# A change to a kernel

A Trainium2 kernel in raw Bass. Each change is traced through the code before it is run; then its result is given, and at the end why.

## The inputs

From the reference program:

~~~python
kernel_name = 'mk_gnn_preln_d2_gnn_r32_0f3869'
~~~

The reference program's inputs, by name, type and shape:

~~~text
x: float32 [3125, 64]
src: int32 [53125]
dst: int32 [53125]
edge_attr_16: float32 [53125, 16]
L0_gnn_W0: float32 [64, 64]
L0_gnn_b0: float32 [64]
L0_gnn_W1: float32 [64, 64]
L0_gnn_b1: float32 [64]
L0_gnn_W2: float32 [64, 64]
L0_gnn_b2: float32 [64]
L1_gnn_W_att1: float32 [144, 144]
L1_gnn_b_att1: float32 [144]
L1_gnn_W_att2: float32 [1, 144]
L1_gnn_b_att2: float32 [1]
L1_gnn_W_lin: float32 [64, 64]
L1_gnn_b_lin: float32 [64]
L1_gnn_W_ih: float32 [192, 64]
L1_gnn_b_ih: float32 [192]
L1_gnn_W_hh: float32 [192, 64]
L1_gnn_b_hh: float32 [192]
~~~

## The kernel

This version passes the check below. Parts that the changes do not touch are left out, as marked.

~~~python
import concourse.bass as bass
from concourse import mybir
from contextlib import ExitStack
F32 = mybir.dt.float32
BF16 = mybir.dt.bfloat16
F16 = mybir.dt.float16
I32 = mybir.dt.int32
ALU = mybir.AluOpType
ACT = mybir.ActivationFunctionType
AX = mybir.AxisListType
P = 128
N, D, ED, E = 3125, 64, 16, 53125
H1 = 2 * D + ED
NB = -(-N // P)
# ... lines 15 to 18 left out
T = -(-E // P)
LAST_P = E // T
# ... lines 21 to 33 left out
HW = H1 + 1
# ... lines 35 to 38 left out
class Chain:
    def __init__(self, eng, sem, base=0):
        self.eng, self.sem, self.base, self.n = eng, sem, base, 0
    def link(self, ins):
        self.n += 1
        ins.then_inc(self.sem, 1)
        self.eng.wait_ge(self.sem, self.base + self.n)
# ... lines 46 to 49 left out
def run_steps(eng, count, lag, unroll, step, head=None):
# ... lines 51 to 56 left out
    if loops:
        with eng.Fori(0, loops) as r:
# ... lines 59 to 64 left out
def known(i):
    return isinstance(i, int)
def gnn_kernel(nc, x, src, dst, attr, w_gcn, b_gcn, w_att1t, b_att1, w_att2, b_att2, w_lint, b_lin,
# ... lines 68 to 71 left out
    with ExitStack() as ctx:
        def sb(name, shape, dt=F32):
            return ctx.enter_context(nc.sbuf_tensor(name, shape, dt))
        keep = dict(
            ident=sb("ident", [P, P]), identb=sb("identb", [P, P], BF16),
# ... lines 77 to 91 left out
def ln_centre(nc, ch, xin, tmp, st):
    ch.link(nc.vector.tensor_reduce(st[:, 0, :], xin, AX.X, ALU.add))
    ch.link(nc.vector.tensor_scalar(st[:, 0, :], st[:, 0, :], 1.0 / D, None, ALU.mult))
    ch.link(nc.vector.tensor_tensor(tmp, xin, st[:, 0, :].unsqueeze(2).to_broadcast([P, NB, D]), ALU.subtract))
# ... lines 96 to 99 left out
def ln_scale(nc, v, ch, tmp, sq, st, std_ready, hout):
    v.wait_ge(std_ready, 1)
    ch.link(nc.vector.reciprocal(st[:, 3, :], st[:, 2, :]))
    ch.link(nc.vector.tensor_tensor(sq, tmp, st[:, 3, :].unsqueeze(2).to_broadcast([P, NB, D]), ALU.mult))
    ch.link(nc.vector.tensor_scalar(hout, sq, 0.0, None, ALU.max))
def rank_and_scatter(nc, ctx, keep, x, src, dst, attr, w_gcn, b_gcn, eye, upper, table, dbg):
    def sb(name, shape, dt=F32):
        return ctx.enter_context(nc.sbuf_tensor(name, shape, dt))
    def sem(name):
        return ctx.enter_context(nc.semaphore(name))
    UN = 16
    HALF = UN // 2
# ... lines 112 to 122 left out
    with ExitStack() as c1:
        def sb1(name, shape, dt=F32):
            return c1.enter_context(nc.sbuf_tensor(name, shape, dt))
        def sem1(name):
            return c1.enter_context(nc.semaphore(name))
# ... lines 128 to 145 left out
        ps_before = c1.enter_context(nc.psum_tensor("ps_before", [P, NB], F32))
        ps_total = c1.enter_context(nc.psum_tensor("ps_total", [P, NB], F32))
        ps_rank = c1.enter_context(nc.psum_tensor("ps_rank", [P, T], F32))
# ... lines 149 to 163 left out
        def edge_parts(dst_tile, dram, per):
# ... lines 165 to 168 left out
            rest = dram[LAST_P * T:E] if len(dram.shape) == 1 else dram[LAST_P * T:E, :]
            rest = rest.unsqueeze(0)
            return [(dst_tile[0:main], full[0:main]), (dst_tile[main:LAST_P], full[main:LAST_P]),
                    (dst_tile[LAST_P:P, 0:LAST_E], rest)]
        with nc.Block() as block:
# ... lines 174 to 188 left out
            def _(act):
                act.dma_start(keep["ident"][:], eye).then_inc(loaded_const, 16)
# ... lines 191 to 199 left out
                nc.scalar.activation(keep["identb"][:], keep["ident"][:], ACT.Copy).then_inc(copied, 1)
                nc.scalar.activation(ident16[:], keep["ident"][:], ACT.Copy).then_inc(copied, 1)
# ... lines 202 to 281 left out
    copied_ring = sem("ring_copied")
    gated = sem("gated")
    scattered = [sem(f"scattered{k}") for k in range(2)]
    split, lo_hots, lo_counted, deg_ready, root_ready, dsteps = (
        sem(x) for x in ("attr_split", "lo_hots", "lo_counted", "inv_deg_ready", "root_ready", "deg_vsteps"))
    rest = sb("attr_rest", [P, HALF, ED])
# ... lines 288 to 291 left out
    ps_bin = ctx.enter_context(nc.psum_tensor("ps_pair_bin", [1, 2, HG], F32))
    var_ready, std_ready, bins_found, bins_turned = (sem(x) for x in ("var_ready", "std_ready", "bins_found", "bins_turned"))
    lo_hot = sb("dst_lo_hot", [P, 2, HALF, P], BF16)
    ideg = sb("inv_deg", [P, NB])
    ps_deg = ctx.enter_context(nc.psum_tensor("ps_deg", [P, NB], F32))
    LOOPS = T // UN
    with nc.Block() as block:
        @block.vector
        def _(v):
            def half(i, k):
                t0 = i * UN + k * HALF
                if not known(i) or i >= 1:
# ... lines 304 to 306 left out
                a = attr_in[:, bass.ds(t0, HALF), :]
                p0, p1, p2, p0_again = (bf[:, :, b, :] for b in range(4))
                nc.vector.tensor_copy(ring_i[:, k, :], row_i[:, bass.ds(t0, HALF)])
                nc.vector.tensor_copy(ring[:, k, :, 0], dst_f[:, bass.ds(t0, HALF)])
                nc.vector.tensor_copy(ring[:, k, :, 1], lo_f[:, bass.ds(t0, HALF)])
                nc.vector.tensor_copy(p0_again, a)
                ch.link(nc.vector.tensor_copy(p0, a))
                ch.link(nc.vector.tensor_tensor(rest[:], a, p0, ALU.subtract))
                ch.link(nc.vector.tensor_copy(p1, rest[:]))
                nc.vector.tensor_tensor(p2, rest[:], p1, ALU.subtract).then_inc(copied_ring, 1)
                if not known(i) or i >= 1:
                    v.wait_ge(lo_counted, i * 2 + k - 1)
                for t in range(HALF):
                    nc.vector.tensor_scalar(bin_hot[:, k, t, :], keep["iota"][:, 0:NB], dst_bin[:, bass.ds(t0 + t, 1)], None, ALU.is_equal)
                    last = nc.vector.tensor_scalar(lo_hot[:, k, t, :], keep["iota"][:, 0:P], dst_lo[:, bass.ds(t0 + t, 1)], None, ALU.is_equal)
# ... lines 322 to 330 left out
            ch.link(nc.vector.tensor_tensor(ended[:], pair_no[:].unsqueeze(2).to_broadcast([P, 2, NB]),
                                            endp[:].unsqueeze(1).to_broadcast([P, 2, NB]), ALU.is_ge))
# ... lines 333 to 343 left out
            ch.link(nc.vector.tensor_tensor(h[:], h[:], keep["dinv"][:, 0:NB].unsqueeze(2).to_broadcast([P, NB, D]), ALU.mult))
# ... lines 345 to 351 left out
        def _(pe):
            def half(i, k):
                pe.wait_ge(lo_hots, i * 2 + k + 1)
                for t in range(HALF):
                    first = known(i) and i + k + t == 0
# ... lines 357 to 365 left out
            for k in range(2):
                last = nc.tensor.matmul(ps_bin[0:1, k, :], pair_bin[0:HG, k:k + 1], keep["ident"][0:HG, 0:HG], start=True, stop=True)
            last.then_inc(bins_turned, 1)
        @block.gpsimd
        def _(pool):
            def half(i, k):
                if not known(i) or 2 * i + k > 0:
# ... lines 373 to 375 left out
                for j in range(HALF):
                    pool.indirect_dma_start(table[:, :], bass.IndirectOffsetOnAxis(ap=ring_i[:, k, j:j + 1], axis=0),
# ... lines 378 to 394 left out
class Loads:
    def __init__(self, eng, name, top, count):
        self.eng, self.top = eng, top
        self.regs = [eng.alloc_register(f"{name}{k}") for k in range(count)]
    def __call__(self, row, at):
        self.eng.load(self.regs, row[0:1, bass.ds(at, len(self.regs))])
        return [self.eng.snap(r, min_val=0, max_val=self.top) for r in self.regs]
LEAD = 4
def adjacency_and_gcn(nc, ctx, keep, table, dbg):
    def sb(name, shape, dt=F32):
        return ctx.enter_context(nc.sbuf_tensor(name, shape, dt))
# ... lines 406 to 413 left out
    with ExitStack() as c1:
        def sb1(name, shape, dt=F32):
            return c1.enter_context(nc.sbuf_tensor(name, shape, dt))
        def sem1(name):
            return c1.enter_context(nc.semaphore(name))
# ... lines 419 to 427 left out
        ps_t = c1.enter_context(nc.psum_tensor("ps_extremes", [P, 4, P], F32))
        ps_row = c1.enter_context(nc.psum_tensor("ps_rows", [1, 4, HG], F32))
        ps_w = c1.enter_context(nc.psum_tensor("ps_window", [P, NG], F32))
        CH = 4
        TC = TT // CH
# ... lines 433 to 439 left out
        with nc.Block() as block:
# ... lines 441 to 453 left out
            def _(pe):
                pe.wait_ge(to_pe, 1)
                for q in range(4):
                    last = nc.tensor.transpose(ps_t[0:HG, q, :], ext[:, q // 2, (q % 2) * HG:(q % 2 + 1) * HG], keep["ident"][:])
                last.then_inc(from_pe, 1)
                pe.wait_ge(to_pe, 2)
                for q in range(4):
                    last = nc.tensor.matmul(ps_row[0:1, q, :], mm[0:HG, q:q + 1], keep["ident"][0:HG, 0:HG], start=True, stop=True)
# ... lines 462 to 465 left out
            def _(v):
# ... lines 467 to 470 left out
                for k in range(CH):
                    v.wait_ge(loaded[k], 16)
                    gs = slice(k * TC // 2, (k + 1) * TC // 2)
                    ch.link(nc.vector.tensor_copy(dst_s[:, gs, :], rec2[:, gs, :, 0]))
                    ch.link(nc.vector.tensor_copy(lo_s[:, gs, :], rec2[:, gs, :, 1]))
# ... lines 476 to 483 left out
                nc.vector.tensor_reduce(mm[0:HG, 0:2], ps_t[0:HG, 0:2, :], AX.X, ALU.min)
                nc.vector.tensor_reduce(mm[0:HG, 2:4], ps_t[0:HG, 2:4, :], AX.X, ALU.max).then_inc(to_pe, 1)
# ... lines 486 to 498 left out
                ch.link(nc.vector.tensor_tensor(rel_s[:], dst_s[:], ps_w[:].unsqueeze(2).to_broadcast([P, NG, 2]), ALU.subtract))
    with ExitStack() as c2:
        def sb2(name, shape, dt=F32):
            return c2.enter_context(nc.sbuf_tensor(name, shape, dt))
        def sem2(name):
            return c2.enter_context(nc.semaphore(name))
        R = 4
        src_hot = sb2("src_hot", [P, R, 2, P], BF16)
        dst_hot = sb2("dst_hot", [P, R, 2, WIN], BF16)
        apart = sb2("src_apart", [P, R, 2, P], F16)
        far = sb2("far_dst", [P, NG, 2])
        far2 = sb2("far_mask", [P, NG, 2])
        ps = [c2.enter_context(nc.psum_tensor(f"ps_counts{k}", [P, WIN], F32)) for k in range(R)]
# ... lines 512 to 521 left out
        with nc.Block() as block:
            @block.scalar
            def _(act):
                def one(i, u, live):
                    if live(0):
                        for j in range(2):
                            last = nc.scalar.activation(apart[:, u % R, j, :], keep["iota"][:, 0:P], ACT.Abs,
                                                        bias=lo_s[:, bass.ds(i, 1), j], scale=-1.0)
                        last.then_inc(apart_ready, 1)
                    if live(1):
                        act.wait_ge(apart_ready, i)
                        if not known(i) or i > R:
                            act.wait_ge(counted, i - R)
                        nc.scalar.activation(src_hot[:, (u - 1) % R, :, :], apart[:, (u - 1) % R, :, :], ACT.Relu, bias=1.0, scale=-1.0).then_inc(src_hots, 1)
                run_steps(act, NG, 1, 8, one)
            @block.vector
            def _(v):
# ... lines 539 to 541 left out
                ch.link(nc.vector.tensor_copy(diag, keep["identb"][:].unsqueeze(1).to_broadcast([P, NB - 1, P])))
# ... lines 543 to 545 left out
                def one(i, u, live):
                    if u == 0:
                        at[0] = load(win_i, i + LEAD - 2)
                    if live(0):
                        if not known(i) or i >= R:
                            v.wait_ge(counted, i - R + 1)
                        for j in range(2):
                            last = nc.vector.tensor_scalar(dst_hot[:, u % R, j, :], keep["iota"][:], rel_s[:, bass.ds(i, 1), j], None, ALU.is_equal)
                        last.then_inc(dst_hots, 1)
                    if live(2):
                        v.wait_ge(counted, i - 1)
                        if not known(i) or i >= 3:
                            v.wait_ge(added, i - 2)
                        win = adj[:, bass.ds(at[0][u], WIN)]
                        nc.vector.tensor_tensor(win, win, ps[(u - 2) % R][:], ALU.add).then_inc(added, 1)
# ... lines 561 to 563 left out
            def _(pe):
                def one(i, u, live):
                    if live(0):
                        pe.wait_ge(src_hots, i + 1)
                        pe.wait_ge(dst_hots, i + 1)
                        if not known(i) or i >= R:
                            pe.wait_ge(added, i - R + 1)
                        count(u % R).then_inc(counted, 1)
                run_steps(pe, NG, 0, 8, one)
        with nc.Block() as block:
            @block.vector
            def _(v):
                ch = Chain(v, vsteps, 2)
                wide = v.value_load(flag_i[0:1, 0:1], min_val=0, max_val=1)
                with v.If(wide != 0):
# ... lines 579 to 582 left out
                    with v.Fori(0, 7) as k:
                        with v.Fori(0, NG) as g:
                            v.load(load, bin_i[0:1, bass.ds(g + LEAD, 1)])
                            col = v.snap(load, min_val=0, max_val=(NB - 1) * AC)
                            for j in range(2):
                                nc.vector.tensor_scalar(src_hot[:, 0, j, :], keep["iota"][:, 0:P], lo_s[:, bass.ds(g, 1), j], None, ALU.is_equal)
                                last = nc.vector.tensor_scalar(dst_hot[:, 0, j, :], keep["iota"][:], far[:, bass.ds(g, 1), j], None, ALU.is_equal)
                            last.then_inc(far_hots, 1)
                            v.wait_ge(far_counted, k * NG + g + 1)
                            win = adj[:, bass.ds(col + k * WIN, WIN)]
# ... lines 593 to 616 left out
    if "x1" in dbg:
        with nc.semaphore("dbg_x1") as s, nc.Block() as block:
# ... lines 619 to 622 left out
def gcn_layers(nc, ctx, keep, adj):
    def sb(name, shape, dt=F32):
        return ctx.enter_context(nc.sbuf_tensor(name, shape, dt))
    def sem(name):
        return ctx.enter_context(nc.semaphore(name))
    def psum(name, shape):
        return [ctx.enter_context(nc.psum_tensor(f"{name}{k}", shape, F32)) for k in range(2)]
# ... lines 630 to 636 left out
    ps_agg, ps_t, ps_o = psum("ps_agg", [P, 3, D]), psum("ps_aggt", [P, P]), psum("ps_out", [P, D])
    first_ready, parts_ready, gathered, summed, turned, turned_c, multiplied, finished, vsteps, ends, weights_ready = (
        sem(x) for x in ("first_ready", "parts_ready", "agg_gathered", "agg_summed", "agg_turned", "agg_turned_c", "multiplied",
                         "tile_finished", "layer_vsteps", "layer_ends", "layer_weights"))
    with nc.Block() as block:
        @block.tensor
        def _(pe):
            with pe.Fori(0, 3) as layer:
                pe.wait_ge(first_ready, layer + 1)
                for m in range(NB + 2):
# ... lines 647 to 656 left out
                    if 1 <= m <= NB:
                        pe.wait_ge(summed, layer * NB + m)
                        if m >= 3:
                            pe.wait_ge(turned_c, layer * NB + (m - 2))
                        nc.tensor.transpose(ps_t[1 - u][:], agg[:, 1 - u, :], keep["ident"][:]).then_inc(turned, 1)
                    if m >= 2:
                        pe.wait_ge(turned_c, layer * NB + (m - 1))
# ... lines 664 to 669 left out
        def _(act):
            with act.Fori(0, 3) as layer:
                for m in range(NB):
                    act.wait_ge(turned, layer * NB + (m + 1))
                    if m >= 2:
                        act.wait_ge(multiplied, layer * NB + (m - 1))
                    nc.scalar.activation(agg_t[:, m % 2, :], ps_t[m % 2][0:D, :], ACT.Copy).then_inc(turned_c, 1)
        @block.vector
        def _(v):
# ... lines 679 to 687 left out
            with v.Fori(0, 3) as layer:
                nc.vector.tensor_scalar(w_now[:], keep["wg"][:, bass.ds(layer, 1), :], 1.0, None, ALU.mult).then_inc(weights_ready, 1)
                for m in range(NB + 2):
                    u = m % 2
                    if m < NB:
                        v.wait_ge(gathered, layer * NB + (m + 1))
                        if m >= 2:
                            v.wait_ge(turned, layer * NB + (m - 1))
# ... lines 696 to 698 left out
                    if m >= 2:
# ... lines 700 to 706 left out
                        ch.link(nc.vector.scalar_tensor_tensor(r, ps_o[u][:].unsqueeze(1), dinv, keep["bg"][:, bass.ds(layer, 1), :], ALU.mult, ALU.add))
# ... lines 708 to 718 left out
class Bins:
    def __init__(self, eng, count):
        self.eng = eng
        self.regs = [eng.alloc_register(f"bin{k}") for k in range(count)]
    def __call__(self, row, at):
        self.eng.load(self.regs, row[0:1, bass.ds(at, len(self.regs))])
        return [self.eng.snap(r, min_val=0, max_val=NB - 1) for r in self.regs]
def attention(nc, ctx, keep, table, qtable, w_att1t, b_att1, w_att2, b_att2, w_lint, b_lin,
              w_iht, b_ih, w_hht, b_hh, part_mask, out, dbg):
    def sb(name, shape, dt=F32):
        return ctx.enter_context(nc.sbuf_tensor(name, shape, dt))
# ... lines 730 to 733 left out
    w_hh = sb("w_hh_sb", [D + 1, 3 * D])
    acc = sb("acc", [P, NB, D + 1])
    with ExitStack() as c1:
        node_tables(nc, c1, keep, p3, gi, acc, w_edge, w2, w_hh, qtable, w_att1t, b_att1, w_att2, b_att2,
# ... lines 738 to 740 left out
    with ExitStack() as c3:
        gru(nc, c3, keep, gi, w_hh, acc, out)
def node_tables(nc, ctx, keep, p3, gi, acc, w_edge, w2, w_hh, qtable, w_att1t, b_att1, w_att2, b_att2,
                w_lint, b_lin, w_iht, b_ih, w_hht, b_hh, part_mask):
    def sb(name, shape, dt=F32):
        return ctx.enter_context(nc.sbuf_tensor(name, shape, dt))
    def sem(name):
        return ctx.enter_context(nc.semaphore(name))
# ... lines 749 to 755 left out
    rest = sb("p_rest", [P, 2, HW])
    we, we_r, we_p, mask = sb("w_edge_f", [P, HW]), sb("w_edge_rest", [P, HW]), sb("w_edge_p", [P, 3, HW], BF16), sb("part_mask_sb", [P, 3])
    ps_t = [ctx.enter_context(nc.psum_tensor(f"ps_ht{k}", [P, P], F32)) for k in range(2)]
    ps_a = [ctx.enter_context(nc.psum_tensor(f"ps_source{k}", [P, HW], F32)) for k in range(2)]
    ps_q = [ctx.enter_context(nc.psum_tensor(f"ps_target{k}", [P, 3 * D + QL], F32)) for k in range(2)]
    weights, zeroed, normed, var_r, std_r, vsteps = (
        sem(x) for x in ("node_weights", "node_zeroed", "node_normed", "var_ready2", "std_ready2", "node_vsteps"))
    tiled, turned, turned_c, made, kept_a, kept_p, stored = (
        sem(x) for x in ("tiled", "h_turned_ready", "h_turned_copied", "made", "kept_act", "kept_parts", "stored"))
    loads = [(w_node[0:D, A1:A1 + H1], w_att1t[0:D, :]), (w_node[0:D, G1:G1 + 3 * D], w_iht),
             (w_node[0:D, Q1:Q1 + H1], w_att1t[D + ED:H1, :]), (w_node[0:D, L1:L1 + D], w_lint),
             (w_node[D:D + 1, A1:A1 + H1], b_att1.unsqueeze(0)),
             (w_node[D:D + 1, G1:G1 + 3 * D], b_ih.unsqueeze(0)),
             (w_node[D:D + 1, L1:L1 + D], b_lin.unsqueeze(0)),
# ... lines 770 to 772 left out
             (w_hh[0:D, :], w_hht), (w_hh[D:D + 1, :], b_hh.unsqueeze(0))]
# ... lines 774 to 776 left out
    with nc.Block() as block:
# ... lines 778 to 793 left out
        def _(act):
# ... lines 795 to 798 left out
            def one(i, u, live):
                if live(0):
                    if not known(i) or i >= 2:
                        act.wait_ge(turned, i - 1)
                    nc.scalar.activation(tile[:, u:u + 1, 0:D], keep["h"][:, bass.ds(i, 1), :], ACT.Copy).then_inc(tiled, 1)
                if live(1):
                    act.wait_ge(turned, i)
                    if not known(i) or i >= 3:
                        act.wait_ge(made, i - 2)
                    nc.scalar.activation(h_t[0:D, 1 - u, :], ps_t[1 - u][0:D, :], ACT.Copy).then_inc(turned_c, 1)
                if live(2):
                    m = i - 2
                    act.wait_ge(made, i - 1)
                    nc.scalar.activation(gi[:, bass.ds(m, 1), :], ps_q[u][:, 0:3 * D].unsqueeze(1), ACT.Copy)
                    nc.scalar.activation(ql[:, bass.ds(m, 1), :], ps_q[u][:, 3 * D:].unsqueeze(1), ACT.Copy).then_inc(kept_a, 1)
            run_steps(act, NB, 2, 2, one)
        @block.tensor
        def _(pe):
            pe.wait_ge(weights, 16 * NW)
            pe.wait_ge(zeroed, 2)
            def one(i, u, live):
                if live(0):
                    pe.wait_ge(tiled, i + 1)
                    if not known(i) or i >= 2:
                        pe.wait_ge(turned_c, i - 1)
                    nc.tensor.transpose(ps_t[u][:], tile[:, u, :], keep["ident"][:]).then_inc(turned, 1)
                if live(1):
                    pe.wait_ge(turned_c, i)
                    if not known(i) or i >= 3:
# ... lines 828 to 831 left out
                    nc.tensor.matmul(ps_q[v][:], h_t[:, v, :], w_node[:, HW:L1 + D], start=True, stop=True).then_inc(made, 1)
            run_steps(pe, NB, 1, 2, one)
        @block.vector
        def _(v):
# ... lines 836 to 854 left out
            def one(i, u, live):
                if live(0):
                    v.wait_ge(made, i + 1)
                    ch.base, ch.n = before + i * 3, 0
                    part = [p3[:, bass.ds(i, 1), k, :] for k in range(3)]
                    r = rest[:, u:u + 1, :]
                    ps = ps_a[u][:].unsqueeze(1)
# ... lines 862 to 867 left out
def edge_attention(nc, ctx, keep, p3, w_edge, w2, acc, table, qtable):
    def sb(name, shape, dt=F32):
        return ctx.enter_context(nc.sbuf_tensor(name, shape, dt))
    def sem(name):
        return ctx.enter_context(nc.semaphore(name))
    def psum(name, shape, dt=F32, n=2):
        return [ctx.enter_context(nc.psum_tensor(f"{name}{k}", shape, dt)) for k in range(n)]
    U = 16
    R = 8
# ... lines 877 to 883 left out
    hot = sb("hot", [P, R, 2, P], BF16)
    neg = sb("neg", [P, 4, 2, P], BF16)
    turn = sb("turn", [P, R, 4, P], BF16)
# ... lines 887 to 889 left out
    by_src = sb("by_src", [P, R, 2, P])
# ... lines 891 to 894 left out
    rise = sb("top_rise", [P, R])
# ... lines 896 to 904 left out
    ready, setup, idx_ready, gated = (sem(x) for x in ("att_ready", "att_setup", "idx_ready", "gated2"))
    rec_in = [sem(f"rec_in{k}") for k in range(U // GR)]
    gathered = [sem(f"gathered{k}") for k in range(U)]
    (hots, turned, turned_c, negated, hidden, added, scored, laid, by_source, topped, top_back,
     shifts, weighed, aggregated, summed) = (
        sem(x) for x in ("hots2", "turned2", "turned_c2", "negated", "hidden", "hid_added", "scored", "laid", "by_source",
                         "topped", "top_back", "shifts", "weighed", "aggregated", "summed2"))
    c_top = sem("c_top")
    def done(eng, sem, i, back):
        if not known(i) or i >= back:
            eng.wait_ge(sem, i - back + 1)
    tview = table[0:TRASH, :].rearrange("(p t) c -> p t c", t=TT)
    with nc.Block() as block:
        @block.sync
        def _(sp):
            def one(i, u, live):
                if u % GR == 0:
                    if not known(i) or i >= U:
                        sp.wait_ge(turned, i - U + GR)
                        sp.wait_ge(hots, i - U + GR)
                    sp.dma_start(rec[:, 2 * u:2 * (u + GR), :], tview[:, bass.ds(i * 2, 2 * GR), :]).then_inc(rec_in[u // GR], 16)
# ... lines 926 to 929 left out
        def _(pool):
            pool.wait_ge(ready, 1)
            def one(i, u, live):
# ... lines 933 to 936 left out
                for t in (2 * u, 2 * u + 1):
                    pool.indirect_dma_start(rows[:, t, :], None, qtable[:, :],
                                            bass.IndirectOffsetOnAxis(ap=idx[:, t:t + 1], axis=0)).then_inc(gathered[u], 16)
            run_steps(pool, NG, 0, U, one, head=U)
        @block.tensor
        def _(pe):
# ... lines 943 to 945 left out
            def one(i, u, live):
                if u == 0:
                    at[0] = bins(bin_i, i + AHEAD - 2)
                if live(1):
                    w = (u - 1) % R
                    done(pe, hots, i, 1)
                    done(pe, turned_c, i, 3)
# ... lines 953 to 957 left out
                    last.then_inc(turned, 1)
                if live(2):
                    w = (u - 2) % R
                    done(pe, turned_c, i, 2)
# ... lines 962 to 964 left out
                    for j in range(2):
                        for k in SPLIT3:
                            nc.tensor.matmul(ps_hid[w % 2][:, j, :], turn[:, w, j, :], p3[:, bass.ds(at[0][u], 1), k, :],
                                             start=(k == 0), stop=False)
                        last = nc.tensor.matmul(ps_hid[w % 2][:, j, :], turn[:, w, 2 + j, :], w_edge[:], start=False, stop=True)
                    last.then_inc(hidden, 1)
                if live(4):
                    w = (u - 4) % R
                    done(pe, laid, i, 4)
                    done(pe, topped, i, 6)
                    for j in range(2):
                        last = nc.tensor.transpose(ps_src[w % 2][:, j, :], by_src[:, w, j, :], keep["ident"][:])
                    last.then_inc(by_source, 1)
                if live(6):
                    w = (u - 6) % R
                    done(pe, topped, i, 6)
                    done(pe, shifts, i, 7)
                    for j in range(2):
                        for k in range(2):
                            last = nc.tensor.matmul(ps_top[:, j:j + 1], turn[:, w, j, :], parts[:, w % 4, k:k + 1],
# ... lines 985 to 996 left out
        def _(act):
            act.wait_ge(ready, 1)
            def one(i, u, live):
                if live(8):
                    w = (u - 8) % R
# ... lines 1002 to 1007 left out
                if live(1):
                    w = (u - 1) % R
                    done(act, turned, i, 1)
                    done(act, top_back, i, 9)
                    nc.scalar.activation(turn[:, w, :, :], ps_turn[w % 2][:], ACT.Copy).then_inc(turned_c, 1)
                if live(3):
                    w = (u - 3) % R
# ... lines 1015 to 1022 left out
                if live(1):
                    w = (u - 1) % R
                    done(act, hots, i, 1)
                    done(act, laid, i, 5)
                    nc.scalar.activation(neg[:, w % 4, :, :], hot[:, w, :, :], ACT.Copy, bias=-BIG, scale=BIG).then_inc(negated, 1)
            run_steps(act, NG, 8, U, one, head=U)
        @block.vector
        def _(v):
            nc.vector.memset(gate[:], 1.0)
            nc.vector.memset(top[:], -BIG)
            nc.vector.memset(bin_i[:], 0).then_inc(setup, 1)
            v.wait_ge(setup, 1)
            nc.vector.tensor_copy(bin_i[0:1, AHEAD:AHEAD + NG], keep["bin_row"][0:1, 0:NG]).then_inc(setup, 1)
            v.wait_ge(setup, 2)
            v.sem_inc(ready, 1)
            bins = Bins(v, U + 5)
            at = [None]
            def take_targets(w, start):
                v.wait_ge(rec_in[w // GR], start + U)
                nc.vector.tensor_copy(idx[:, 2 * w:2 * w + 2 * GR], rec[:, 2 * w:2 * w + 2 * GR, 0]).then_inc(idx_ready, GR)
            assert U == 16
            take_targets(0, 0)
            def one(i, u, live):
                if u == 0:
                    at[0] = bins(bin_i, i + AHEAD - 10)
                s5, s6 = (u - 5) % 4, (u - 6) % 4
                def top_at(back):
                    return top[:, bass.ds(at[0][u + 10 - back], 1)]
                def top_step(back, n):
                    v.wait_ge(c_top, (i - back) * 6 + n)
                if u % GR == 0 and live(-GR):
                    take_targets((u + GR) % U, i - u + (U if u + GR >= U else 0))
                if live(0):
                    nc.vector.tensor_scalar(hot[:, u % R, 0, :], keep["iota"][:, 0:P], rec[:, 2 * u, 1:2], None, ALU.is_equal)
                if live(6):
                    v.wait_ge(topped, i - 5)
                    nc.vector.scalar_tensor_tensor(new[:, s6:s6 + 1], parts[:, s6, 0:1], -1.0, parts[:, s6, 1:2], ALU.mult, ALU.subtract).then_inc(c_top, 1)
                if live(0):
                    nc.vector.tensor_scalar(hot[:, u % R, 1, :], keep["iota"][:, 0:P], rec[:, 2 * u + 1, 1:2], None, ALU.is_equal).then_inc(hots, 1)
                if live(6):
                    top_step(6, 4)
                    nc.vector.tensor_tensor(rise[:, (u - 6) % R:(u - 6) % R + 1], new[:, s6:s6 + 1], top_at(6), ALU.subtract).then_inc(c_top, 1)
                if live(3):
                    w = (u - 3) % U
                    done(v, hidden, i, 3)
                    nc.vector.tensor_tensor(hid[:, w % 4, :, :], ps_hid[w % 2][:], rows[:, 2 * w:2 * w + 2, 0:HW], ALU.add).then_inc(added, 1)
                if live(6):
                    top_step(6, 5)
                    nc.vector.tensor_scalar(top_at(6), new[:, s6:s6 + 1], 1.0, None, ALU.mult).then_inc(c_top, 1)
                if live(5):
                    done(v, by_source, i, 5)
                    nc.vector.tensor_reduce(mx[:, s5:s5 + 1], ps_src[(u - 5) % 2][:].rearrange("p j e -> p (j e)"), AX.X, ALU.max).then_inc(c_top, 1)
                def score_half(j):
                    return nc.vector.scalar_tensor_tensor(junk[:, w % 4, j, :], hid[:, w % 4, j, :], 0.0, w2[:], ALU.max, ALU.mult,
                                                          accum_out=score[:, w % 4, j:j + 1])
                if live(3):
                    done(v, added, i, 3)
                    score_half(0)
                if live(5):
                    top_step(5, 1)
                    nc.vector.tensor_tensor(mx2[:, s5:s5 + 1], mx[:, s5:s5 + 1], top_at(5), ALU.max).then_inc(c_top, 1)
                if live(3):
                    score_half(1).then_inc(scored, 1)
                if live(5):
                    top_step(5, 2)
                    nc.vector.tensor_scalar(parts[:, s5, 0:1], mx2[:, s5:s5 + 1], -1.0, None, ALU.mult).then_inc(c_top, 1)
                if live(10):
                    w10 = (u - 10) % 4
                    done(v, aggregated, i, 10)
                    a = acc[:, bass.ds(at[0][u], 1), :]
                    nc.vector.scalar_tensor_tensor(a, a, scale[:, w10:w10 + 1], ps_sum[:].unsqueeze(1), ALU.mult, ALU.add).then_inc(summed, 1)
                if live(5):
                    top_step(5, 3)
                    nc.vector.scalar_tensor_tensor(parts[:, s5, 1:2], mx2[:, s5:s5 + 1], -1.0, parts[:, s5, 0:1], ALU.mult, ALU.subtract).then_inc(topped, 1)
                if live(7):
                    w7 = (u - 7) % 4
                    done(v, top_back, i, 7)
                    nc.vector.tensor_scalar(shift[:, w7, :], ps_top[:], 1.0, None, ALU.mult).then_inc(shifts, 1)
            run_steps(v, NG, 10, U, one, head=U)
def gru(nc, ctx, keep, gi, w_hh, acc, out):
    def sb(name, shape, dt=F32):
        return ctx.enter_context(nc.sbuf_tensor(name, shape, dt))
# ... lines 1105 to 1118 stand in the diff
    x, h = keep["x"], keep["h"]
    with nc.Block() as block:
        @block.gpsimd
# ... lines 1122 to 1131 stand in the diff
                group(g)
            last()
        @block.scalar
        def _(act):
            act.wait_ge(begun, 1)
            act.wait_ge(zeroed, 2)
            def gates(g):
# ... lines 1139 to 1171 stand in the diff
            nc.vector.memset(m_t[D:D + 1, :, :], 1.0).then_inc(zeroed, 1)
            nc.vector.tensor_scalar(has[:], acc[:, :, 0], 0.5, None, ALU.is_ge)
            ch.link(nc.vector.tensor_scalar(den[:], acc[:, :, 0], 0.5, None, ALU.max))
            ch.link(nc.vector.reciprocal(den[:], den[:]))
            nc.vector.tensor_tensor(msg[:], acc[:, :, 1:D + 1], den[:].unsqueeze(2).to_broadcast([P, NB, D]), ALU.mult).then_inc(begun, 1)
            before = ch.n
# ... lines 1178 to 1184 stand in the diff
                z, t, n = rz[:, gs, D:2 * D], t1[:, gs, :], nn[:, gs, :]
                if k == 0:
                    v.wait_ge(kept, (g + 1) * G)
                    nc.vector.tensor_tensor(rz[:, gs, :], gi[:, gs, 0:2 * D], gh[:, gs, 0:2 * D], ALU.add).then_inc(summed, 1)
                elif k == 1:
                    v.wait_ge(gated, g + 1)
                    ch.link(nc.vector.tensor_tensor(t, rz[:, gs, 0:D], gh[:, gs, 2 * D:3 * D], ALU.mult))
                    nc.vector.tensor_tensor(n, t, gi[:, gs, 2 * D:3 * D], ALU.add).then_inc(pre_n, 1)
                elif k == 2:
                    ch.n = 1
                    v.wait_ge(n_done, g + 1)
                    ch.link(nc.vector.tensor_tensor(t, msg[:, gs, :], n, ALU.subtract))
                    ch.link(nc.vector.tensor_tensor(t, t, z, ALU.mult))
                elif k == 3:
                    ch.n = 3
                    ch.link(nc.vector.tensor_tensor(t, t, n, ALU.add))
                    ch.link(nc.vector.tensor_tensor(t, t, h[:, gs, :], ALU.subtract))
                else:
                    ch.n = 5
                    ch.link(nc.vector.tensor_tensor(t, t, has[:, gs].unsqueeze(2).to_broadcast([P, G, D]), ALU.mult))
                    nc.vector.tensor_tensor(xh[:, gs, :], xh[:, gs, :], t, ALU.add).then_inc(finished, 1)
            v.wait_ge(added, 1)
            def group(g):
                for k in range(G):
                    take(g, k)
                    if not known(g) or g >= 1:
                        cell(g - 1, k)
            def rest():
                for k in range(G):
                    cell(GROUPS - 1, k)
            groups(v, lambda: group(0), group, rest)
        @block.sync
        def _(sp):
            ov = out.rearrange("(t p) d -> p t d", p=BN)
            def store(g):
                sp.wait_ge(finished, g + 1)
                for a, b in node_parts():
                    sp.dma_start(ov[a:b, bass.ds(g * G, G), :], xh[a:b, bass.ds(g * G, G), :]).then_inc(stored, 16)
            with sp.Fori(0, GROUPS) as g:
                store(g)
            sp.wait_ge(stored, 2 * 16 * GROUPS)
_OUT = ((N, D), "float32")
def kernel(x, src, dst, edge_attr_16, L0_gnn_W0, L0_gnn_b0, L0_gnn_W1, L0_gnn_b1, L0_gnn_W2, L0_gnn_b2,
           L1_gnn_W_att1, L1_gnn_b_att1, L1_gnn_W_att2, L1_gnn_b_att2, L1_gnn_W_lin, L1_gnn_b_lin,
           L1_gnn_W_ih, L1_gnn_b_ih, L1_gnn_W_hh, L1_gnn_b_hh):
    import numpy as np
    import concourse.bacc as bacc
    from concourse.bass_utils import run_bass_kernel_spmd
    def turned(w):
        return np.ascontiguousarray(np.asarray(w).T)
    arrays = dict(
        x=x, src=src, dst=dst, attr=edge_attr_16,
        w_gcn=np.stack([np.asarray(w) for w in (L0_gnn_W0, L0_gnn_W1, L0_gnn_W2)]),
        b_gcn=np.stack([np.asarray(b) for b in (L0_gnn_b0, L0_gnn_b1, L0_gnn_b2)]),
        w_att1t=turned(L1_gnn_W_att1), b_att1=L1_gnn_b_att1, w_att2=L1_gnn_W_att2, b_att2=L1_gnn_b_att2,
        w_lint=turned(L1_gnn_W_lin), b_lin=L1_gnn_b_lin, w_iht=turned(L1_gnn_W_ih), b_ih=L1_gnn_b_ih,
        w_hht=turned(L1_gnn_W_hh), b_hh=L1_gnn_b_hh,
        part_mask=np.repeat(np.array([[w == k for k in SPLIT3] for w in W_PART], np.float32), ED, axis=0),
        eye=np.eye(P, dtype=np.float32), upper=np.triu(np.ones((P, P), np.float32), 1),
    )
    nc = bacc.Bacc("TRN2", target_bir_lowering=False, num_devices=1)
    ins, args = {}, {}
    for name, a in arrays.items():
        a = np.ascontiguousarray(a)
        ins[f"in_{name}"] = a
        args[name] = nc.dram_tensor(f"in_{name}", a.shape, mybir.dt.from_np(a.dtype), kind="ExternalInput").ap()
    args["out"] = nc.dram_tensor("out_0", _OUT[0], F32, kind="ExternalOutput").ap()
    gnn_kernel(nc, **args)
    r = run_bass_kernel_spmd(nc, [ins], core_ids=[0])
    return r.results[0]["out_0"]
~~~

## The check

Each version is built for the chip and then run in the instruction-level simulator with its race detector on. The run must end, and the outputs must be finite and agree with the reference within bounds. A version can fail by a data race, a semaphore race, a deadlock, NaN or inf, wrong values, a read of memory that it has not written, or a refusal by the build. The simulator fills memory that was never written with NaN and refuses most reads of bytes that still belong to an earlier tile. The race detector takes semaphore waits and drains, with what follows from them, as order. Queue order serves between TensorE's matmuls and transposes, except in the row-tile case below; on another engine it does not order a compute instruction's write after an earlier compute instruction's read, whatever the distance. It also counts as data races, when nothing orders them, two engines on one PSUM bank and 32-partition quadrant, reads included; two matmuls from different row tiles of one tiling mode into one bank and quadrant; and two Pool instructions in which different Q7 cores both read or both write the same 16 partitions, the cores being counted from each operand's start partition. A wait on an engine's compute instruction covers its earlier compute instructions. Most reads of SBUF or PSUM bytes last written under another tensor's name are refused, padding included.

## Change 1, to the kernel above

~~~diff
--- before.py
+++ after.py
@@ -1105,14 +1105,15 @@
     def sem(name):
         return ctx.enter_context(nc.semaphore(name))
     G = 5
+    R = 3
     GROUPS = NB // G
     msg, gh = sb("message", [P, NB, D]), sb("gates_msg", [P, NB, 3 * D])
     den, has = sb("den", [P, NB]), sb("has_edge", [P, NB])
-    tile, m_t = sb("msg_tile", [P, 2, P]), sb("msg_turned", [D + 1, 2, P])
+    tile, m_t = sb("msg_tile", [P, R, P]), sb("msg_turned", [D + 1, R, P])
     rz, nn, t1 = sb("rz", [P, NB, 2 * D]), sb("nn", [P, NB, D]), sb("gru_t1", [P, NB, D])
     xh = sb("x_plus_h", [P, NB, D])
-    ps_t = [ctx.enter_context(nc.psum_tensor(f"ps_mt{k}", [P, P], F32)) for k in range(2)]
-    ps_g = [ctx.enter_context(nc.psum_tensor(f"ps_gates{k}", [P, 3 * D], F32)) for k in range(2)]
+    ps_t = [ctx.enter_context(nc.psum_tensor(f"ps_mt{k}", [P, P], F32)) for k in range(R)]
+    ps_g = [ctx.enter_context(nc.psum_tensor(f"ps_gates{k}", [P, 3 * D], F32)) for k in range(R)]
     zeroed, begun, vsteps, tiled, turned, turned_c, made, kept, added, summed, gated, pre_n, n_done, finished, stored = (
         sem(x) for x in ("gru_zeroed", "msg_ready", "gru_vsteps", "gru_tiled", "gru_turned", "gru_turned_c", "gru_made",
                          "gru_kept", "x_h_added", "gru_summed", "gru_gated", "gru_pre_n", "gru_n", "gru_finished", "out_stored"))
@@ -1122,10 +1123,9 @@
         def _(pool):
             nc.gpsimd.memset(tile[:], 0.0).then_inc(zeroed, 1)
             nc.gpsimd.tensor_tensor(xh[:], x[:], h[:], ALU.add).then_inc(added, 1)
-        def slot_free(eng, sem, i, k):
-            back = 1 if k == 0 else 2
-            if not known(i) or i >= back:
-                eng.wait_ge(sem, i - back + 1)
+        def slot_free(eng, sem, i):
+            if not known(i) or i >= 2:
+                eng.wait_ge(sem, i - 1)
         def groups(eng, first, group, last):
             first()
             with eng.Fori(1, GROUPS) as g:
@@ -1139,33 +1139,45 @@
                 gs = bass.ds(g * G, G)
                 act.wait_ge(summed, g + 1)
                 nc.scalar.activation(rz[:, gs, :], rz[:, gs, :], ACT.Sigmoid).then_inc(gated, 1)
+            def candidate(g):
+                gs = bass.ds(g * G, G)
                 act.wait_ge(pre_n, g + 1)
                 nc.scalar.activation(nn[:, gs, :], nn[:, gs, :], ACT.Tanh).then_inc(n_done, 1)
-            def turn(g, k):
-                i, u = g * G + k, k % 2
-                slot_free(act, turned, i, k)
-                nc.scalar.activation(tile[:, u:u + 1, 0:D], msg[:, bass.ds(i, 1), :], ACT.Copy).then_inc(tiled, 1)
+            def copy_turned(i, k):
                 act.wait_ge(turned, i + 1)
-                slot_free(act, made, i, k)
-                nc.scalar.activation(m_t[0:D, u, :], ps_t[u][0:D, :], ACT.Copy).then_inc(turned_c, 1)
+                slot_free(act, made, i)
+                nc.scalar.activation(m_t[0:D, k % R, :], ps_t[k % R][0:D, :], ACT.Copy).then_inc(turned_c, 1)
             def group(g):
                 for k in range(G):
-                    turn(g, k)
+                    i = g * G + k
+                    slot_free(act, turned, i)
+                    nc.scalar.activation(tile[:, k % R:k % R + 1, 0:D], msg[:, bass.ds(i, 1), :], ACT.Copy).then_inc(tiled, 1)
+                    if not known(i) or i >= 1:
+                        copy_turned(i - 1, (k - 1) % G)
                     if k == 1 and (not known(g) or g >= 1):
                         gates(g - 1)
-            groups(act, lambda: group(0), group, lambda: gates(GROUPS - 1))
+                    if k == 2 and (not known(g) or g >= 1):
+                        candidate(g - 1)
+            def rest():
+                copy_turned(NB - 1, G - 1)
+                gates(GROUPS - 1)
+                candidate(GROUPS - 1)
+            groups(act, lambda: group(0), group, rest)
         @block.tensor
         def _(pe):
+            def multiply(i, k):
+                pe.wait_ge(turned_c, i + 1)
+                slot_free(pe, kept, i)
+                nc.tensor.matmul(ps_g[k % R][:], m_t[:, k % R, :], w_hh[:], start=True, stop=True).then_inc(made, 1)
             def group(g):
                 for k in range(G):
-                    i, u = g * G + k, k % 2
+                    i = g * G + k
                     pe.wait_ge(tiled, i + 1)
-                    slot_free(pe, turned_c, i, k)
-                    nc.tensor.transpose(ps_t[u][:], tile[:, u, :], keep["ident"][:]).then_inc(turned, 1)
-                    pe.wait_ge(turned_c, i + 1)
-                    slot_free(pe, kept, i, k)
-                    nc.tensor.matmul(ps_g[u][:], m_t[:, u, :], w_hh[:], start=True, stop=True).then_inc(made, 1)
-            groups(pe, lambda: group(0), group, lambda: None)
+                    slot_free(pe, turned_c, i)
+                    nc.tensor.transpose(ps_t[k % R][:], tile[:, k % R, :], keep["ident"][:]).then_inc(turned, 1)
+                    if not known(i) or i >= 1:
+                        multiply(i - 1, (k - 1) % G)
+            groups(pe, lambda: group(0), group, lambda: multiply(NB - 1, G - 1))
         @block.vector
         def _(v):
             ch = Chain(v, vsteps)
@@ -1178,7 +1190,7 @@
             def take(g, k):
                 i = g * G + k
                 v.wait_ge(made, i + 1)
-                nc.vector.tensor_scalar(gh[:, bass.ds(i, 1), :], ps_g[k % 2][:].unsqueeze(1), 1.0, None, ALU.mult).then_inc(kept, 1)
+                nc.vector.tensor_scalar(gh[:, bass.ds(i, 1), :], ps_g[k % R][:].unsqueeze(1), 1.0, None, ALU.mult).then_inc(kept, 1)
             def cell(g, k):
                 gs = bass.ds(g * G, G)
                 ch = Chain(v, vsteps, g * 6 + before)
~~~

### Trace

1. The diff, in order:
   - `R = 3` is new. `tile` goes from [P,2,P] to [P,3,P], and `m_t` from [65,2,P] to [65,3,P].
   - `ps_t` and `ps_g` go from two to three PSUM tensors each.
   - `slot_free` loses `k` and always waits `sem >= i - 1`, skipped when i is a known value below 2.
   - ScalarE: `turn` is split, and the copy out of `ps_t` runs one item late as `copy_turned(i - 1, (k - 1) % G)`. `gates` loses its tanh half to a new `candidate`, called at k == 2. A new `rest` closes the loop.
   - TensorE: the matmul becomes `multiply`, one item late, with a tail call for item 24.
   - VectorE: `take` reads `ps_g[k % R]`.

2. Sizes. N = 3125 gives NB = 25, so GROUPS = 5 and items are 0..24. SBUF grows by 512 bytes per partition for `tile` and 512 for `m_t`, too little to call for a sum. PSUM now holds six tensors, of 512 or 768 bytes per partition. If each has its own bank, that is six of eight. `edge_attention` indexes `ps_turn`, `ps_hid` and `ps_src` by `w % 2` and also uses `ps_top` and `ps_sum`. Its allocation lines are left out, but that is eight tensors, so room for six here is consistent.

3. Could two of these tensors share a bank and collide? In the passing code the sizes were 512, 512, 768, 768. Plain packing would put the second `ps_g` at bytes 1792..2560, across a bank edge. Packing three into one bank would let a transpose into `ps_t` run against the VectorE read of `ps_g[0]`, which nothing ordered there: the old next transpose waited on `tiled` and `turned_c`, never on `kept` for the item just multiplied. The Trainium skill's page on PSUM makes a bank × quadrant the unit of collision, and the check counts it. That the passing kernel survived this rules out such packing and makes separate banks likely, and six tensors fit them.

4. Slot sequence under `k % R`, with the group restarting at slot 0: items 0..4 use 0,1,2,0,1; items 5..9 use 0,1,2,0,1; items 20..24 the same. Slot 0 is used at 0,3,5,8,10; slot 1 at 1,4,6,9; slot 2 at 2,7,12. The shortest reuse distance is 2 (3 to 5, 4 to 6). Does a wait covering item i-2 suffice at the restart? `eng.wait_ge(sem, i - 1)` means i-1 increments, so items 0..i-2 are done. It covers a distance of 2 exactly.

5. Each user of that rule:
   - `tile`, item 5: `slot_free(act, turned, 5)` waits turned >= 4, so transpose 3, the last reader of slot 0, is done.
   - `m_t`, item 5 (copied at i = 6): made >= 4, so matmul 3 is done. Item 6: made >= 5, so matmul 4 is done.
   - `ps_t`, item 6: turned_c >= 5, so copy 4 has read slot 1.
   - `ps_g`, item 6: kept >= 5, so `take` of item 4 has read slot 1.
   - Item 2 waits for 1, harmlessly; items 0 and 1 use fresh slots.

   No reuse gets ahead of its reader.

6. Do delayed calls name the right slot? At k = 0 in group g, `(k - 1) % G` is 4, and 4 % 3 = 1. Item 5g-1 was transposed at k = 4, also slot 1. The tails pass `G - 1` for item 24: slot 1, and `take(4,4)` reads `ps_g[1]`. The producers match too: copy i waits `turned, i + 1`, `multiply` waits `turned_c, i + 1`, `take` waits `made, i + 1`. Names and data agree.

7. First trips. ScalarE: tile 0; tile 1, copy 0 (turned >= 1); tile 2 (turned >= 1), copy 1 (turned >= 2). TensorE: T0 (tiled >= 1); T1 (tiled >= 2), M0 (turned_c >= 1); T2 (tiled >= 3, turned_c >= 1), M1. T1 needs no copy; copy 0 needs only T0. The two advance alternately without a cycle.

8. Middle trip g = 2, where `gates(1)` sits at k = 1 after tile 11 and copy 10. It waits summed >= 2, from `cell(1,0)`, which follows `take(2,0)` on VectorE and needs made >= 11, that is M10. TensorE issues M10 after T11 (tiled >= 12, given just before; turned_c >= 10) and needs turned_c >= 11, given by copy 10, plus kept >= 9, earlier takes. So `gates(1)` is reachable. `candidate(1)` at k = 2, after tile 12 and copy 11, waits pre_n >= 2, from `cell(1,1)` after `take(2,1)`, needing M11. M11 follows T12 (tiled >= 13, given) and needs turned_c >= 12 (given) and kept >= 10 (take 9, earlier). `cell(1,1)` also waits gated >= 2, already issued on ScalarE. Neither makes a cycle.

9. Could copy 10 itself be stuck before `gates(1)`? It needs T10 and made >= 9. T10 follows M8, whose kept >= 7 means take 6. That take precedes `cell(0,1)`, and later takes wait on `gates(0)` and `candidate(0)`, both issued in group 1 on ScalarE. Nothing points forward.

10. Last trip. ScalarE ends with tile 24, copy 23, then `rest()`: copy 24 (turned >= 25, made >= 23), `gates(4)`, `candidate(4)`. TensorE ends T24, M23, M24. VectorE does `take(4,4)` on made >= 25, then `cell(4,0)` on kept >= 25, giving summed 5; gated 5, pre_n 5 and n_done 5 follow. All counts reach their totals: 25 increments each for the item semaphores, 5 for the group ones.

11. Does separating sigmoid from tanh unorder anything? `candidate` touches only `nn`, behind `pre_n`. `cell` at k == 2 reads `z` from `rz`; VectorE had already waited gated >= g+1 at k == 1. That order remains.

12. Initial contents. The memset of `tile[:]` by the Pool engine covers all three slots, and `m_t[D:D+1, :, :]` fills the ones row of all three. ScalarE waits zeroed >= 2 before its first write; TensorE inherits this through `tiled` and `turned_c`. The third PSUM slots are first written by T2 and M2 before any read. Nothing unwritten is read.

13. Operand rules: transposes write 128 fp32 columns and matmuls 192, under the 512 of one bank; K = 65 and partition starts are unchanged. Each semaphore keeps a single producing engine except `zeroed`, awaited at its full count. The loop helper's `first()`, `Fori(1, GROUPS)` and `last()` are all printed.

14. Weighing: no fault is found. The riskiest access is the group restart, item 5 after 3 and 6 after 4, at distance 2; `eng.wait_ge(sem, i - 1)` closes it in all four buffers. The version is expected to pass.

Verdict before the run: it passes the check (chance of passing: 92 in 100).

### Result

The version passed the check.

## Why change 1 passed

A near version deadlocked:

~~~text
DeadlockException: Deadlock detected!
simulate(): machine quiescent with 5 timeline(s) still parked — deadlock:
  Core 0: PE waits for ACT, ACT waits for DVE, DVE waits for PE.
  The program has branches, so an instruction said to be still to come may never run.
  Core 0: PE is stuck at I-10001 (EventSemaphore, just before kernel.py:1172): gru_tiled (Sem215) is 7 and must be >= 8. ACT I-9859 (Activation, kernel.py:1152) adds 1 on each pass of its loop, and ACT is stuck in that loop at I-10655; 4 more instructions would add to it.
[cut]
~~~

From that version to this one:

~~~diff
--- before.py
+++ after.py
@@ -1140,4 +1140,6 @@
                 act.wait_ge(summed, g + 1)
                 nc.scalar.activation(rz[:, gs, :], rz[:, gs, :], ACT.Sigmoid).then_inc(gated, 1)
+            def candidate(g):
+                gs = bass.ds(g * G, G)
                 act.wait_ge(pre_n, g + 1)
                 nc.scalar.activation(nn[:, gs, :], nn[:, gs, :], ACT.Tanh).then_inc(n_done, 1)
@@ -1155,7 +1157,10 @@
                     if k == 1 and (not known(g) or g >= 1):
                         gates(g - 1)
+                    if k == 2 and (not known(g) or g >= 1):
+                        candidate(g - 1)
             def rest():
                 copy_turned(NB - 1, G - 1)
                 gates(GROUPS - 1)
+                candidate(GROUPS - 1)
             groups(act, lambda: group(0), group, rest)
         @block.tensor
~~~

The riskiest place is where ScalarE waits inside its group loop for VectorE work that needs later items. The tanh waits `pre_n, g + 1`, which comes from `cell(g, 1)`, behind `take(g + 1, 1)`. For g = 0 that take needs item 6's matmul (`made` >= 7). TensorE issues `multiply(6, 1)` after transpose 7, which needs `tiled` >= 8, and it also needs `turned_c` >= 7.

In the near version the tanh sat in `gates`, at k == 1. In group 1 ScalarE has then issued tiles 0..6 and copies up to item 5. It waits for `pre_n` without having issued tile 7 or copy 6. This agrees with the message: `gru_tiled` "is 7 and must be >= 8", PE waits for ACT, ACT for DVE, DVE for PE. The exact VectorE wait is cut, so `made` >= 7 is likely.

Here `if k == 2` with `candidate(g - 1)` puts the tanh after tile 7 and copy 6, so M6 can issue. The sigmoid can stay at k == 1, because `cell(0, 0)` needs only M5, behind transpose 6.

The rule comes from the code: each engine passes its own waits in program order, so no wait may depend on an instruction issued later on that same engine.

On a chip. No chip run of this version is shown, and a pass in the simulator leaves that open.

The trace in hindsight. The forecast was right. Step 8 decided it: it followed `candidate(1)` through `take(2,1)`, M11 and T12 back to tile 12 and copy 11, both already issued, which is the dependence that broke the near version. Recounted, its values hold: `tiled` >= 13, `turned_c` >= 12, `kept` >= 10. The distance-2 sums of steps 4 and 5 hold too. Step 14 names slot reuse as the riskiest access, although the near run failed at the place of step 8. Step 2's eight tensors and step 3's separate banks rest on left-out lines and inference; the pass settles that the six tensors fit and do not collide in the simulator.

To carry over. When a software pipeline delays one engine's stage by an item, recheck every wait inside another engine's loop: trace the awaited value back and confirm that each instruction it needs on the waiting engine is issued before that wait.
